# A change to a kernel

A Trainium2 kernel in raw Bass. Each change is traced through the code before it is run; then its result is given, and at the end why.

## The inputs

The reference program's inputs, by name, type and shape:

~~~text
x: float32 [128, 64, 128]
ctx_1024: float32 [128, 64, 128]
mask_BxS2_ik0: int32 [128, 64]
mask_BxSxS2_bf1: bool [128, 64, 64]
L0_xattn_Wq: float32 [128, 128]
L0_xattn_bq: float32 [128]
L0_xattn_Wk: float32 [128, 128]
L0_xattn_bk: float32 [128]
L0_xattn_Wv: float32 [128, 128]
L0_xattn_bv: float32 [128]
L0_xattn_Wo: float32 [128, 128]
L0_xattn_bo: float32 [128]
L0_ffn_Wr: float32 [128, 16]
L0_ffn_br: float32 [16]
L0_ffn_W1: float32 [16, 128, 256]
L0_ffn_b1: float32 [16, 256]
L0_ffn_W2: float32 [16, 256, 128]
L0_ffn_b2: float32 [16, 128]
L1_xattn_Wq: float32 [128, 128]
L1_xattn_Wkv: float32 [128, 256]
L1_xattn_Wo: float32 [128, 128]
L1_ffn_up: float32 [8, 256, 128]
L1_ffn_gate: float32 [8, 256, 128]
L1_ffn_down: float32 [8, 128, 256]
L1_ffn_router: float32 [8, 128]
L1_ffn_w_up_s: float32 [256, 128]
L1_ffn_w_gate_s: float32 [256, 128]
L1_ffn_w_down_s: float32 [128, 256]
~~~

## The kernel

This version passes the check below. Parts that the changes do not touch are left out, as marked.

~~~python
from contextlib import ExitStack
import concourse.bass as bass
from concourse import mybir
F32 = mybir.dt.float32
BF16 = mybir.dt.bfloat16
I32 = mybir.dt.int32
U32 = mybir.dt.uint32
U8 = mybir.dt.uint8
ALU = mybir.AluOpType
ACT = mybir.ActivationFunctionType
AX = mybir.AxisListType
P = 128
B, S, C = 128, 64, 128
TILES = B * S // P
GROUPS = TILES // 2
GT = 2 * P
# ... lines 17 to 19 left out
H0, D0 = 16, 8
PAIRS = H0 // 2
STRIPS = 4
PER = H0 // STRIPS
# ... lines 24 to 30 left out
def needed(count):
    return not isinstance(count, int) or count > 0
def settle(eng, passed):
    eng.sem_inc(passed, 1)
def within(t, n):
    return not isinstance(t, int) or 0 <= t < n
# ... lines 37 to 43 left out
def opening(nc, A, R):
    n = TILES // X_CHUNKS
    with ExitStack() as ctx:
        sem = lambda name: R.semaphore(nc, "op_" + name)
# ... lines 48 to 57 left out
        first = [(R.w0[n][:, :], A["a0_" + n]) for n in ("wk", "wq", "wv", "wo")]
        first += [(R.bv[:, :], A["a0_bv"]), (R.bq[:, :], A["a0_bq"]), (R.bk[:, :], A["a0_bk"]), (R.pad_i[:, :], A["pad"])]
        first += [(R.bo[:, u, :], A["a0_bo"].partition_broadcast(P)) for u in range(2)]
        later = [(R.w1[n][:, :], A["a1_" + n]) for n in ("wq", "wk", "wv", "wo")]
        for tag, (wr, br) in R.router.items():
            later += [(wr[:, :], A[tag + "_wr"]), (br[:, :], A[tag + "_br"].partition_broadcast(P))]
# ... lines 64 to 66 left out
        def _(sp):
            for c in range(X_CHUNKS):
                tiles = slice(c * n, (c + 1) * n)
                if c == 1:
                    for g in range(2):
                        sp.dma_start(R.ctxT[:, g, :], A["ctxT"][:, GT * g:GT * (g + 1)]).then_inc(R.ctx_first[g], 16)
# ... lines 73 to 82 left out
        def _(pool):
# ... lines 84 to 86 left out
            chained(1, pool.memset(R.ident[:, :], 0.0))
            chained(2, pool.affine_select(out=R.ident[:, :], in_=R.ident[:, :], compare_op=ALU.not_equal, fill=1.0,
# ... lines 89 to 95 left out
            for s in range(STRIPS):
                rows = slice(s * P // STRIPS, (s + 1) * P // STRIPS)
                for c in range(2):
                    first_row = c * P // STRIPS
                    chained(9 + 4 * s + 2 * c, pool.affine_select(
                        out=R.causal[rows, c, :], in_=R.causal[rows, c, :], compare_op=ALU.is_ge, fill=BIG,
                        base=first_row, pattern=[[-1, S]], channel_multiplier=1))
                    chained(10 + 4 * s + 2 * c, pool.affine_select(
                        out=R.pick[rows, c, :], in_=R.pick[rows, c, :], compare_op=ALU.not_equal, fill=1.0,
                        base=first_row, pattern=[[-1, S]], channel_multiplier=1))
            chained(25, pool.iota(R.count[:, :], pattern=[[1, R.count.shape[1]]], base=0, channel_multiplier=0))
            chained(26, pool.memset(R.vx0[:, :, :, :, :, :], 0.0))
            for h in range(2):
                rows = slice(h * S, (h + 1) * S)
                chained(27 + h, pool.memset(R.vx0[rows, :, :, :, h, D0], 1.0))
        @block.tensor
        def _(pe):
            pe.wait_ge(spread_ready, 1)
            pe.matmul(ps_b[:, 0:P], bvs[:, :], R.w0["wo"][:, :], start=True, stop=True).then_inc(bias_done, 1)
        @block.vector
        def _(dve):
# ... lines 117 to 124 left out
            dve.tensor_scalar(R.sharp[:, :], R.pad_i[:, :], 0, D0 ** -0.5, ALU.not_equal, ALU.mult).then_inc(sharp_made, 1)
# ... lines 126 to 130 left out
class Deviations:
    def __init__(self, nc, ctx, R, tag, first, last):
        sem = lambda name: R.semaphore(nc, f"{tag}_{name}")
        self.R, self.tiles = R, slice(first, last)
        self.half = ctx.enter_context(nc.sbuf_tensor(tag + "_half", [P, last - first], F32))
        self.link, self.var_done, self.sd_done, self.ready = sem("link"), sem("var_done"), sem("sd_done"), sem("rstd_ready")
        self.away_ready = sem("away_ready")
    def first_half(self, dve):
        R, half, link, t = self.R, self.half, self.link, self.tiles
        mean = lambda k: R.stats[:, t, 3 * k + 1]
        m2 = lambda k: R.stats[:, t, 3 * k + 2]
        dve.tensor_tensor(R.mean[:, t], mean(0), mean(1), ALU.add).then_inc(link, 1)
        dve.tensor_tensor(half[:, :], mean(0), mean(1), ALU.subtract).then_inc(link, 1)
        dve.tensor_tensor(R.rstd[:, t], m2(0), m2(1), ALU.add).then_inc(link, 1)
        dve.wait_ge(link, 3)
        dve.tensor_scalar(R.mean[:, t], R.mean[:, t], 0.5, None, ALU.mult).then_inc(link, 1)
        dve.tensor_tensor(half[:, :], half[:, :], half[:, :], ALU.mult).then_inc(link, 1)
        dve.tensor_scalar(R.rstd[:, t], R.rstd[:, t], 1.0 / C, None, ALU.mult).then_inc(link, 1)
        dve.wait_ge(link, 6)
        dve.scalar_tensor_tensor(R.rstd[:, t], half[:, :], 0.25, R.rstd[:, t], ALU.mult, ALU.add).then_inc(self.var_done, 1)
    def second_half(self, dve):
        R, t = self.R, self.tiles
        dve.wait_ge(self.sd_done, 1)
        dve.reciprocal(R.rstd[:, t], R.rstd[:, t]).then_inc(self.ready, 1)
        dve.wait_ge(self.ready, 1)
        dve.scalar_tensor_tensor(R.away[:, t], R.mean[:, t], -1.0, R.rstd[:, t], ALU.mult, ALU.mult).then_inc(self.away_ready, 1)
    def on_scalar(self, act):
        t = self.tiles
        act.wait_ge(self.var_done, 1)
        act.activation(self.R.rstd[:, t], self.R.rstd[:, t], ACT.Sqrt, bias=self.R.eps[:, 0:1]).then_inc(self.sd_done, 1)
def layer0_attention(nc, A, R, N):
    NT, NG, E = TILES, GROUPS, N.experts
    CHUNKS = [8] * 6 + [4] * 4
    FIRST = [sum(CHUNKS[:c]) for c in range(len(CHUNKS) + 1)]
    LATE = 3
    CHOOSES = {FIRST[c + 1] // 2 - 1 + LATE: c for c in range(len(CHUNKS))}
    RANKED = [i + 2 if i < NG else i + 1 for i in CHOOSES]
    PLACES = [i + 1 if i < NG else i for i in RANKED]
    LAST = NG + LATE
    assert FIRST[-1] == NT
    def place(G):
        return slice(2 * G - max(f for f in FIRST if f <= 2 * G), 2 * G + 2 - max(f for f in FIRST if f <= 2 * G))
    def passes(body, first=0, last=LAST):
        for i in range(first, last + 1):
            body(i // 2, i % 2, i // 2)
    with ExitStack() as ctx:
        sb = lambda name, shape, dt=F32: ctx.enter_context(nc.sbuf_tensor("a0_" + name, shape, dt))
        ps = lambda name, shape: ctx.enter_context(nc.psum_tensor("a0_" + name, shape, F32))
        sem = lambda name: R.semaphore(nc, "a0_" + name)
        x_sb, ident, w = R.x, R.ident, R.w0
        ctxT = R.ctxT
        xn, xnT = sb("xn", [P, 2, C]), sb("xnT", [P, GT])
        qx, kb, kx = sb("qx", [P, 2, GT]), sb("kb", [P, 2, GT]), sb("kx", [P, 2, PER, GT])
        vx = R.vx0
        mx, rec = sb("mx", [P, 2, H0]), sb("rec", [P, 2, H0])
        pr = sb("pr", [P, 2, H0, S])
        prT = sb("prT", [P, 2, PAIRS, P])
        ao, aoT = sb("ao", [P, 2, H0, D0]), sb("aoT", [P, GT])
        K = Ranks(nc, ctx, A, R, N, max(CHUNKS))
        DEV = Deviations(nc, ctx, R, "n0b", TILES // X_CHUNKS, TILES)
        (wr, br) = R.router["f0"]
        st, mv = sb("st", [P, 4, 6]), sb("mv", [P, 4, 2])
        var, rstd, minus, away = (sb(n, [P, 4]) for n in ("var", "rstd", "minus", "away"))
        xnT2 = sb("xnT2", [P, GT])
        ps_s = ps("ps_s", [P, STRIPS, 512])
        ps_t = ps("ps_t", [P, PAIRS, P])
        ps_p = ps("ps_p", [P, 512])
        ps_o = ps("ps_o", [P, 512])
        o_cols = ps_o[:, 0:2 * H0 * (D0 + 1)].rearrange("p (u h c) -> p u h c", u=2, c=D0 + 1)
        l_ps = ps_o[:, 2 * H0 * (D0 + 1):2 * H0 * (D0 + 1) + 2 * E]
        y_ps = ps_o[:, 0:GT].rearrange("p (u c) -> p u c", u=2)
        first_rank = 2 * H0 * (D0 + 1) + 2 * E
        rank_ps = ps_o[:, first_rank:first_rank + (max(CHUNKS) + 1) * E].rearrange("p (t e) -> p t e", e=E)
        v_ps = ps_p[:, GT:2 * GT].rearrange("p (b j d) -> p b j d", b=4, d=D0)
        loaded = [sem(f"loaded{g}") for g in range(2)]
        passed, ones_made, earlier_made, zeros_made = sem("passed"), sem("ones_made"), sem("earlier_made"), sem("zeros_made")
        st0_done, slots_done, table_ready = sem("st0_done"), sem("slots_done"), sem("table_ready")
        xn_ready, xb_done, xk_done, xnT_ready, kb_ready = (sem(n) for n in ("xn_ready", "xb_done", "xk_done", "xnT_ready", "kb_ready"))
        kx_cleared, kx_loaded = sem("kx_cleared"), [sem(f"kx_loaded{g}") for g in range(2)]
        qv_done, qv_ready = sem("qv_done"), sem("qv_ready")
        s_done, mx_done, d_ready, p_ready = sem("s_done"), sem("mx_done"), sem("d_ready"), sem("p_ready")
        t_done, t_evac, o_done = sem("t_done"), sem("t_evac"), sem("o_done")
        rec_done, ao_ready, aoT_done, aoT_ready = sem("rec_done"), sem("ao_ready"), sem("aoT_done"), sem("aoT_ready")
        y_done, x_done = sem("y_done"), sem("x_done")
        st_done, ag_done, var_ready, rstd_ready = sem("st_done"), sem("ag_done"), sem("var_ready"), sem("rstd_ready")
        away2_ready = sem("away2_ready")
        rT_done, rT_ready, l_done, l_ready = (sem(n) for n in ("rT_done", "rT_ready", "l_done", "l_ready"))
        n = TILES // X_CHUNKS
        block = ctx.enter_context(nc.Block(no_gpsimd_drain=True))
        @block.sync
        def _(sp):
            def load(G, g):
                sp.wait_ge(qv_done, G - 1)
                sp.dma_start(ctxT[:, g, :], A["ctxT"][:, GT * G:GT * (G + 1)]).then_inc(loaded[g], 16)
            def spread(G, g):
                sp.wait_ge(kb_ready, G + 1)
                if needed(G - 1):
                    sp.wait_ge(s_done, G - 1)
                for j in range(PER):
                    rows = slice(j, P, PER)
                    sp.dma_start(kx[rows, g, j, :], kb[rows, g, :]).then_inc(kx_loaded[g], 16)
            for place, data in R.later_loads:
                sp.dma_start(place, data).then_inc(R.later_loaded, 16)
            sp.wait_ge(kx_cleared, 1)
            for G in range(NG):
                spread(G, G % 2)
                if G + 2 < NG:
                    load(G + 2, G % 2)
            K.load_weights(sp, shared=False)
            sp.wait_ge(R.later_loaded, 16 * R.later)
            sp.wait_ge(zeros_made, 1)
            K.clear_tails(sp, R.zeros[:, :, :], N.experts // 2)
        @block.gpsimd
        def _(pool):
            def bias(G):
                pool.wait_ge(xn_ready, 2 * G + 2)
                settle(pool, passed)
                pool.tensor_tensor(x_sb[:, bass.ds(2 * G, 2), :], x_sb[:, bass.ds(2 * G, 2), :], R.bo[:, :, :], ALU.add).then_inc(xb_done, 1)
            def inverse(D):
                pool.wait_ge(ag_done, D + 1)
                settle(pool, passed)
                if needed(D):
                    pool.wait_ge(K.kept, 2 * D)
                pool.tensor_scalar(var[:, :], mv[:, :, 1], EPS, None, ALU.add).then_inc(var_ready, 1)
                pool.tensor_scalar(minus[:, :], mv[:, :, 0], -1.0, None, ALU.mult).then_inc(var_ready, 1)
                pool.wait_ge(var_ready, 2 * D + 2)
                settle(pool, passed)
                pool.tensor_tensor(rstd[:, :], var[:, :], R.minus_half[:, :], ALU.pow).then_inc(rstd_ready, 1)
                pool.wait_ge(rstd_ready, D + 1)
                settle(pool, passed)
                pool.tensor_tensor(away[:, :], minus[:, :], rstd[:, :], ALU.mult).then_inc(away2_ready, 1)
            pool.memset(kx[:, :, :, :], 0.0).then_inc(kx_cleared, 1)
            pool.memset(R.vx1[:, :, :, :], 0.0).then_inc(ones_made, 1)
            pool.memset(R.ones[:, :], 1.0).then_inc(ones_made, 1)
            pool.wait_ge(ones_made, 2)
            for h in range(2):
                pool.memset(R.vx1[h * S:(h + 1) * S, :, :, P + h], 1.0).then_inc(ones_made, 1)
            pool.wait_ge(ones_made, 4)
            pool.affine_select(out=R.earlier[:, :], in_=R.ones[:, :], compare_op=ALU.is_gt, fill=0.0,
                               base=0, pattern=[[1, P]], channel_multiplier=-1).then_inc(earlier_made, 1)
            pool.wait_ge(earlier_made, 1)
            pool.memset(R.kx1[:, :, :, :], 0.0).then_inc(earlier_made, 1)
            pool.wait_ge(earlier_made, 2)
# ... lines 274 to 277 left out
            def body(p, k, low):
                i = 2 * p + k
                if k == 1 and low >= 1 and within(i - LATE, NG):
# ... lines 281 to 303 left out
        def _(dve):
# ... lines 305 to 317 left out
            def scores(u):
                return ps_s[:, :, u * PER * S:(u + 1) * PER * S].rearrange("p s (j k) -> p s j k", j=PER)
# ... lines 320 to 323 left out
            def below(i, u):
# ... lines 325 to 327 left out
                peaks = mx[:, u, :].rearrange("p (s j a) -> p s j a", s=STRIPS, a=1).broadcast_to([P, STRIPS, PER, S])
                dve.tensor_tensor(pr[:, u, :, :].rearrange("p (s j) k -> p s j k", s=STRIPS), scores(u), peaks,
                                  ALU.subtract).then_inc(d_ready, 1)
            def shares(g):
                dve.wait_ge(o_done, g + 1)
                dve.reciprocal(rec[:, :, :], o_cols[:, :, :, D0]).then_inc(rec_done, 1)
                dve.wait_ge(rec_done, g + 1)
                dve.tensor_tensor(ao[:, :, :, :], o_cols[:, :, :, 0:D0],
                                  rec[:, :, :].rearrange("p u (h a) -> p u h a", a=1).broadcast_to([P, 2, H0, D0]),
                                  ALU.mult).then_inc(ao_ready, 1)
            def keep_logits(r):
                dve.wait_ge(l_done, r + 1)
                dve.tensor_tensor(K.logits[:, place(r), :], l_ps.rearrange("p (u e) -> p u e", u=2),
                                  br[:, :].rearrange("p (a e) -> p a e", a=1).broadcast_to([P, 2, E]), ALU.add).then_inc(l_ready, 1)
            def add_output(g):
                dve.wait_ge(y_done, g + 1)
                dve.wait_ge(xb_done, g + 1)
                dve.tensor_tensor(x_sb[:, bass.ds(2 * g, 2), :], y_ps, x_sb[:, bass.ds(2 * g, 2), :], ALU.add).then_inc(x_done, 1)
# ... lines 346 to 353 left out
            def body(p, k, low):
                i = 2 * p + k
                scored, added = within(i, NG), within(i - 1, NG)
                routed = 2 * low + k >= LATE and within(i - LATE, NG)
                if within(i - 2, NG):
                    statistics(i - 2, k)
                if k == 1 and routed:
# ... lines 361 to 370 left out
                if LATE < i <= NG + LATE:
                    dve.wait_ge(l_ready, i - LATE)
                    K.best_of(dve, 2 * (i - LATE - 1), place(i - LATE - 1))
# ... lines 374 to 383 left out
                if routed:
                    keep_logits(i - LATE)
# ... lines 386 to 398 left out
        def _(act):
# ... lines 400 to 407 left out
                    t = 2 * G + u
                    act.activation(xn[:, u, :], x_sb[:, t, :], ACT.Identity, scale=R.rstd[:, t:t + 1], bias=R.away[:, t:t + 1]).then_inc(xn_ready, 1)
            def second_norm(r, D, k):
                act.wait_ge(away2_ready, D + 1)
                for u in range(2):
                    m = 2 * (1 - k) + u
                    last = act.activation(K.xn_all[:, 2 * r + u, :], x_sb[:, 2 * r + u, :], ACT.Identity, scale=rstd[:, m:m + 1],
                                          bias=away[:, m:m + 1])
                last.then_inc(K.kept, 1)
            def keys(G, g):
                if needed(G // 2):
                    act.wait_ge(kx_loaded[g], 16 * PER * (G // 2))
                act.activation(kb[:, g, :], ps_p[:, GT:2 * GT], ACT.Identity, bias=R.bk[:, 0:1]).then_inc(kb_ready, 1)
            def turned(G):
                act.wait_ge(xk_done, G + 1)
                act.activation(xnT[:, :], ps_p[:, 0:GT], ACT.Copy).then_inc(xnT_ready, 1)
            def qv(G, g):
                act.wait_ge(qv_done, G + 1)
                for e in range(2):
                    rows = slice(e * S, (e + 1) * S)
                    act.activation(vx[rows, g, :, :, e, 0:D0], v_ps[rows], ACT.Copy)
                act.activation(qx[:, g, :], ps_p[:, 0:GT], ACT.Identity, bias=R.bq[:, 0:1]).then_inc(qv_ready, 1)
            def weigh(i, u):
                act.wait_ge(d_ready, 2 * i + u + 1)
                settle(act, passed)
                act.activation(pr[:, u, :, :], pr[:, u, :, :], ACT.Exp, scale=R.sharp[:, bass.ds(2 * i + u, 1)]).then_inc(p_ready, 1)
            def evacuate(i, u):
                for half in range(2):
                    js = slice(4 * half, 4 * half + 4)
                    act.wait_ge(t_done, 4 * i + 2 * u + half + 1)
                    act.activation(prT[:, u, js, :], ps_t[:, js, :], ACT.Copy).then_inc(t_evac, 1)
            norm(0)
            turned(0)
            norm(1)
            keys(0, 0)
            qv(0, 0)
            DEV.on_scalar(act)
            def body(p, k, low):
                i = 2 * p + k
                routed = 2 * low + k >= LATE and within(i - LATE, NG)
                if within(i - 1, NG):
                    weigh(i - 1, 1)
                if within(i + 1, NG):
                    turned(i + 1)
                    keys(i + 1, 1 - k)
                if within(i - 1, NG):
                    evacuate(i - 1, 1)
                if within(i + 2, NG):
                    norm(i + 2)
                if routed and i <= NG + 1:
                    second_norm(i - LATE, p - 2 + k, k)
                if i == NG + 1:
                    second_norm(NG - 1, p - 1, 0)
                if within(i, NG):
# ... lines 462 to 468 stand in the diff
                if within(i + 1, NG):
                    qv(i + 1, 1 - k)
                if within(i, NG):
                    evacuate(i, 0)
            passes(body)
            act.wait_ge(zeros_made, 1)
            K.blank_rows(act, mybir.EngineType.Activation, R.zeros[:, :, :], N.experts // 2, N.experts)
        @block.tensor
        def _(pe):
            def proj_xk(G, g, use):
                if use == 0:
                    pe.wait_ge(R.ctx_first[g], 16)
                else:
                    pe.wait_ge(loaded[g], 16 * use)
                pe.wait_ge(xn_ready, 2 * G + 2)
                if needed(G):
                    pe.wait_ge(qv_ready, G)
                for u in range(2):
                    pe.transpose(ps_p[:, u * P:(u + 1) * P], xn[:, u, :], ident[:, :])
                pe.matmul(ps_p[:, GT:2 * GT], w["wk"][:, :], ctxT[:, g, :], start=True, stop=True).then_inc(xk_done, 1)
            def proj_qv(G, g):
                pe.wait_ge(xnT_ready, G + 1)
                pe.wait_ge(kb_ready, G + 1)
                for b in range(4):
                    for e in range(2):
                        pe.matmul(ps_p[e * S:(e + 1) * S, GT + b * S:GT + (b + 1) * S],
                                  ctxT[:, g, b * S:(b + 1) * S], w["wv"][:, e * S:(e + 1) * S], start=True, stop=True)
                pe.matmul(ps_p[:, 0:GT], w["wq"][:, :], xnT[:, :], start=True, stop=True).then_inc(qv_done, 1)
            def scores(i, g):
                pe.wait_ge(qv_ready, i + 1)
                pe.wait_ge(kx_loaded[g], 16 * PER * (i // 2 + 1))
                if needed(2 * i):
                    pe.wait_ge(d_ready, 2 * i)
                at = [(slice(32 * s, 32 * s + 32), slice(b * S, (b + 1) * S), s) for s in range(STRIPS) for b in range(2)]
                for c in range(2):
                    keys = slice(c * S // 2, S)
                    for rows, q, s in at:
                        hidden = R.causal[rows, c:c + 1, keys].broadcast_to([32, 2 * PER, keys.stop - keys.start])
                        pe.matmul(ps_s[q, s, :].rearrange("p (h k) -> p h k", k=S)[:, :, keys], R.pick[rows, c, :], hidden, start=(c == 0), stop=False,
                                  skip_group_check=True, tile_position=(rows.start, q.start))
                for u in range(2):
                    for rows, q, s in at:
                        tokens = slice(u * P + q.start, u * P + q.stop)
                        last = pe.matmul(ps_s[q, s, u * PER * S:(u + 1) * PER * S], qx[rows, g, tokens], kx[rows, g, :, tokens],
                                         start=False, stop=True, skip_group_check=True, tile_position=(rows.start, q.start))
                last.then_inc(s_done, 1)
# ... lines 515 to 521 stand in the diff
                    if u == 1:
                        pe.wait_ge(t_evac, 4 * i + half + 1)
                    for j in range(4 * half, 4 * half + 4):
                        last = pe.transpose(ps_t[:, j, :], pr[:, u, 2 * j:2 * j + 2, :].rearrange("p h k -> p (h k)"), ident[:, :])
                    last.then_inc(t_done, 1)
            def weighted(i, u, g):
                if u == 0 and needed(i):
                    pe.wait_ge(x_done, i)
                if u == 0 and needed(i + 1 - LATE):
                    pe.wait_ge(l_ready, i + 1 - LATE)
                for half in range(2):
                    pe.wait_ge(t_evac, 4 * i + 2 * u + half + 1)
                    for j in range(4 * half, 4 * half + 4):
                        for b in range(2):
                            rows = slice(b * S, (b + 1) * S)
                            last = pe.matmul(ps_o[rows, 144 * u + 18 * j:144 * u + 18 * j + 18], prT[:, u, j, rows],
                                             vx[:, g, 2 * u + b, j, :, :].rearrange("p e c -> p (e c)"), start=True, stop=True)
                if u == 1:
                    last.then_inc(o_done, 1)
            proj_xk(0, 0, 0)
            proj_qv(0, 0)
            proj_xk(1, 1, 0)
            def body(p, k, low):
                i = 2 * p + k
                r = i - LATE
                routed = 2 * low + k >= LATE and within(r, NG)
                if within(i, NG):
                    scores(i, k)
                if i - 1 in RANKED and not within(i - 1, NG):
                    pe.wait_ge(K.read, RANKED.index(i - 1) + 1)
                if within(i - 1, NG):
                    turn(i - 1, 1)
                    if i - 1 in RANKED:
                        pe.wait_ge(K.read, RANKED.index(i - 1) + 1)
                    weighted(i - 1, 0, 1 - k)
                    if i in RANKED:
                        K.rank_matmuls(pe, rank_ps, RANKED.index(i), CHUNKS[RANKED.index(i)])
                    weighted(i - 1, 1, 1 - k)
                if within(i + 1, NG):
                    proj_qv(i + 1, 1 - k)
# ... lines 562 to 568 stand in the diff
                    for u in range(2):
                        last = pe.transpose(ps_t[:, 4 + u, :], ao[:, u, :, :].rearrange("p h d -> p (h d)"), ident[:, :])
                    last.then_inc(aoT_done, 1)
                if within(i, NG):
                    turn(i, 0)
                if routed:
                    pe.wait_ge(rT_ready, r + 1)
                    if r == 0:
                        pe.wait_ge(R.later_loaded, 16 * R.later)
                        pe.wait_ge(earlier_made, 1)
                    if needed(r):
                        pe.wait_ge(l_ready, r)
                    if within(i - 1, NG):
                        pe.wait_ge(ao_ready, i)
                    else:
                        pe.wait_ge(x_done, NG)
                    if i in RANKED and i in PLACES and within(i - 1, NG):
                        pe.wait_ge(K.read, RANKED.index(i) + 1)
                    for v in range(2):
                        for half in range(2):
                            tokens = slice(half * S, (half + 1) * S)
                            last = pe.matmul(l_ps[tokens, v * E:(v + 1) * E], xnT2[:, v * P + half * S:v * P + (half + 1) * S], wr[:, :],
                                             start=True, stop=True)
                    last.then_inc(l_done, 1)
                if i in RANKED and not within(i - 1, NG):
                    pe.wait_ge(l_ready, min(r + 1, NG))
                    K.rank_matmuls(pe, rank_ps, RANKED.index(i), CHUNKS[RANKED.index(i)])
                if within(i - 1, NG):
                    pe.wait_ge(aoT_ready, i)
                    for u in range(2):
                        last = pe.matmul(y_ps[:, u, :], aoT[:, u * P:(u + 1) * P], w["wo"][:, :], start=True, stop=True)
                    last.then_inc(y_done, 1)
                if within(i + 2, NG):
                    proj_xk(i + 2, k, p + 1)
            passes(body)
            pe.wait_ge(slots_done, 1)
            for column in range(3):
                last = pe.matmul(ps_s[0:1, 0, column * P:(column + 1) * P], K.by_partition[:, column:column + 1], ident[:, :], start=True, stop=True)
            last.then_inc(table_ready, 1)
def layer1_attention(nc, A, R, N):
    NG, NB, K = GROUPS, 4, N.top
    AHEAD = 3
    with ExitStack() as ctx:
        sb = lambda name, shape, dt=F32: ctx.enter_context(nc.sbuf_tensor("a1_" + name, shape, dt))
        ps = lambda name, shape: ctx.enter_context(nc.psum_tensor("a1_" + name, shape, F32))
        sem = lambda name: R.semaphore(nc, "a1_" + name)
        w, kx, vx = R.w1, R.kx1, R.vx1
        got = sb("got", [P, 2 * NB, K, C])
        share = sb("share", [P, 2, TILES])
        comb, mv = sb("comb", [P, 2, 2, 6]), sb("mv", [P, 2, 2, 2])
        log_var, rstd = sb("log_var", [P, 2, 2]), sb("rstd", [P, 2, 2])
        ctxT = sb("ctxT", [P, NB, GT])
        mask = sb("mask", [P, NB, 2, S], U8)
        hide = sb("hide", [P, 2, 2, S])
        xn = sb("xn", [P, 2, C])
        xnT, qT = sb("xnT", [P, GT]), sb("qT", [P, 2, GT])
        mx = sb("mx", [P, 2, H1])
        pr = sb("pr", [P, 2, 2, H1, S])
        prT = sb("prT", [P, 2, P])
        rec = sb("rec", [P, 2, H1])
        ao, aoT = sb("ao", [P, 2, H1, D1]), sb("aoT", [P, GT])
        ps_xk, ps_qv, ps_s, ps_t, ps_o, ps_a, ps_y = (ps(n, [P, 512]) for n in ("xk", "qv", "s", "t", "o", "a", "y"))
        scores = ps_s[:, 0:2 * P].rearrange("p (u h k) -> p u h k", u=2, h=H1)
        out_cols = ps_o[:, 0:2 * (P + H1)].rearrange("p (u c) -> p u c", u=2)
        loaded = [sem(f"loaded{g}") for g in range(NB)]
        arrived = [sem(f"arrived{n}") for n in range(2 * NB)]
        share_link, e_ready, taken, comb_st = sem("share_link"), sem("e_ready"), sem("taken"), sem("comb_st")
        var_done, log_ready, rstd_ready = sem("var_done"), sem("log_ready"), sem("rstd_ready")
        hide_ready, passed = sem("hide_ready"), sem("passed")
        xn_ready, xk_done, xnT_ready, kx_ready = sem("xn_ready"), sem("xk_done"), sem("xnT_ready"), sem("kx_ready")
        qv_done, qv_ready, s_done, h_done, mx_done = (sem(n) for n in ("qv_done", "qv_ready", "s_done", "h_done", "mx_done"))
        d_ready, p_ready, t_done, prT_ready, o_done = (sem(n) for n in ("d_ready", "p_ready", "t_done", "prT_ready", "o_done"))
        rec_done, ao_ready, aoT_done, aoT_ready, y_done = (sem(n) for n in ("rec_done", "ao_ready", "aoT_done", "aoT_ready", "y_done"))
        x_done, st_done = sem("x_done"), sem("st_done")
        block = ctx.enter_context(nc.Block(no_gpsimd_drain=True))
        @block.sync
        def _(sp):
            def body(i):
                for g in range(NB):
                    G = NB * i + g
                    if needed(G - NB + 1):
                        sp.wait_ge(hide_ready, G - NB + 1)
                    if needed(G - NB + 1):
                        sp.wait_ge(qv_done, G - NB + 1)
                    sp.dma_start(ctxT[:, g, :], A["ctxT"][:, bass.ds(GT * G, GT)]).then_inc(loaded[g], 16)
                    sp.dma_start(mask[:, g, :, :], A["mask"].rearrange("(t p) k -> p t k", p=P)[:, bass.ds(2 * G, 2), :]).then_inc(loaded[g], 16)
            rounds(sp, body, NG // NB, last=0)
# ... lines 656 to 666 left out
        def _(dve):
# ... lines 668 to 711 left out
            def body(i):
                for g in range(NB):
                    G = NB * i + g
                    coming = (G + AHEAD, (g + AHEAD) % NB, i + (g + AHEAD) // NB)
                    if within(G, NG):
# ... lines 717 to 720 left out
                        for u in range(2):
                            hb = hide[:, g % 2, u, :].rearrange("p (a k) -> p a k", a=1).broadcast_to([P, H1, S])
# ... lines 723 to 727 left out
                    if within(G, NG):
                        dve.wait_ge(mx_done, G + 1)
                        flat = lambda t: t.rearrange("p u h k -> p (u h) k")
                        dve.tensor_tensor(flat(pr[:, g % 2, :, :, :]), flat(pr[:, g % 2, :, :, :]),
                                          mx[:, :, :].rearrange("p u (h a) -> p (u h) a", a=1).broadcast_to([P, 2 * H1, S]), ALU.subtract).then_inc(d_ready, 1)
# ... lines 733 to 736 left out
                    if within(G - 2, NG):
# ... lines 738 to 740 left out
                        dve.tensor_tensor(R.x[:, t, :], ps_y[:, 0:GT].rearrange("p (u c) -> p u c", u=2), R.x[:, t, :], ALU.add).then_inc(x_done, 1)
# ... lines 742 to 744 left out
                    if within(G - 1, NG):
                        if needed(G):
                            dve.wait_ge(o_done, G)
                        dve.reciprocal(rec[:, :, :], out_cols[:, :, P:P + H1]).then_inc(rec_done, 1)
                        if needed(G):
                            dve.wait_ge(rec_done, G)
                        for u in range(2):
                            rb = rec[:, u, :].rearrange("p (h a) -> p h a", a=1).broadcast_to([P, H1, D1])
                            last = dve.tensor_tensor(ao[:, u, :, :], out_cols[:, u, 0:P].rearrange("p (h d) -> p h d", h=H1), rb, ALU.mult)
                        last.then_inc(ao_ready, 1)
# ... lines 755 to 767 left out
        def _(act):
# ... lines 769 to 773 left out
            def xk(G, m):
                act.wait_ge(xk_done, G + 1)
                act.activation(xnT[:, :], ps_xk[:, 0:GT], ACT.Copy).then_inc(xnT_ready, 1)
                for h in range(H1):
                    rows = slice(h * D1, (h + 1) * D1)
                    last = act.activation(kx[rows, m, h, :], ps_xk[rows, GT:2 * GT], ACT.Copy)
                last.then_inc(kx_ready, 1)
            def qv(G, g):
                act.wait_ge(qv_done, G + 1)
                act.activation(qT[:, g % 2, :], ps_qv[:, 0:GT], ACT.Copy)
                for h in range(H1):
                    rows = slice(h * S, (h + 1) * S)
                    last = act.activation(vx[rows, g, :, h * D1:(h + 1) * D1],
                                          ps_qv[rows, GT:2 * GT].rearrange("p (b d) -> p b d", b=4), ACT.Copy)
# ... lines 788 to 801 left out
            def body(i):
                for g in range(NB):
# ... lines 804 to 808 left out
                    if within(G - 2, NG):
                        if needed(G - 1):
                            act.wait_ge(aoT_done, G - 1)
                        act.activation(aoT[:, :], ps_a[:, 0:GT], ACT.Copy).then_inc(aoT_ready, 1)
                    if within(G - 1, NG):
                        if needed(G):
                            act.wait_ge(t_done, G)
                        act.activation(prT[:, :, :], ps_t[:, 0:GT].rearrange("p (u q) -> p u q", u=2), ACT.Copy).then_inc(prT_ready, 1)
# ... lines 817 to 826 left out
        def _(pe):
            def proj_xk(G, g, use):
# ... lines 829 to 832 left out
                for u in range(2):
                    pe.transpose(ps_xk[:, u * P:(u + 1) * P], xn[:, u, :], R.ident[:, :])
                pe.matmul(ps_xk[:, GT:2 * GT], w["wk"][:, :], ctxT[:, g, :], start=True, stop=True).then_inc(xk_done, 1)
            def proj_q(G):
# ... lines 837 to 839 left out
                pe.matmul(ps_qv[:, 0:GT], w["wq"][:, :], xnT[:, :], start=True, stop=True)
            def proj_v(G, g):
                for b in range(4):
                    for h in range(H1):
                        last = pe.matmul(ps_qv[h * S:(h + 1) * S, GT + b * S:GT + (b + 1) * S],
                                         ctxT[:, g, b * S:(b + 1) * S], w["wv"][:, h * S:(h + 1) * S], start=True, stop=True)
# ... lines 846 to 850 left out
            def body(i):
                for g in range(NB):
                    G, m = NB * i + g, g % 2
                    if within(G, NG):
# ... lines 855 to 858 left out
                        for u in range(2):
                            for b in range(2):
                                q = slice(u * P + b * S, u * P + (b + 1) * S)
                                last = pe.matmul(ps_s[b * S:(b + 1) * S, u * P:(u + 1) * P], qT[:, m, q], kx[:, m, :, q], start=True, stop=True)
                        last.then_inc(s_done, 1)
                    if within(G - 2, NG):
                        if needed(G - 1):
                            pe.wait_ge(ao_ready, G - 1)
                        for u in range(2):
                            last = pe.transpose(ps_a[:, u * P:(u + 1) * P], ao[:, u, :, :].rearrange("p h d -> p (h d)"), R.ident[:, :])
                        last.then_inc(aoT_done, 1)
                    if within(G - 1, NG):
                        if needed(G):
                            pe.wait_ge(p_ready, G)
                        for u in range(2):
                            last = pe.transpose(ps_t[:, u * P:(u + 1) * P], pr[:, 1 - m, u, :, :].rearrange("p h k -> p (h k)"), R.ident[:, :])
# ... lines 875 to 877 left out
                    if within(G - 2, NG):
                        if needed(G - 1):
                            pe.wait_ge(aoT_ready, G - 1)
                        if needed(G - 2):
                            pe.wait_ge(x_done, G - 2)
                        for u in range(2):
                            last = pe.matmul(ps_y[:, u * P:(u + 1) * P], aoT[:, u * P:(u + 1) * P], w["wo"][:, :], start=True, stop=True)
# ... lines 885 to 887 left out
                    if within(G - 1, NG):
                        if needed(G):
                            pe.wait_ge(prT_ready, G)
                        if needed(G - 1):
                            pe.wait_ge(ao_ready, G - 1)
                        for u in range(2):
                            for b in range(2):
                                rows = slice(b * S, (b + 1) * S)
# ... lines 896 to 916 left out
class Routing:
    REGION = B * S + SLOT
    def __init__(self, nc, ctx, tag, experts, top, width, final=False):
        sb = lambda name, shape, dt=F32: ctx.enter_context(nc.sbuf_tensor(f"{tag}_{name}", shape, dt))
# ... lines 921 to 942 left out
class Ranks:
    def __init__(self, nc, ctx, A, R, N, most):
        sb = lambda name, shape, dt=F32: ctx.enter_context(nc.sbuf_tensor(f"{N.tag}r_{name}", shape, dt))
        sem = lambda name: R.semaphore(nc, f"{N.tag}r_{name}")
        E, K = N.experts, N.top
        self.nc, self.A, self.R, self.N, self.links = nc, A, R, N, 0
        self.xn_all = sb("xn_all", [P, TILES, N.row]) if N.final else N.xn_all
# ... lines 950 to 965 left out
        self.chosen_ready, self.ranked, self.read, self.routed = (sem(n) for n in ("chosen_ready", "ranked", "read", "routed"))
# ... lines 967 to 1000 left out
    def send(self, pool, c, first, last):
        N = self.N
        pool.wait_ge(self.routed, c + 1)
        pool.wait_ge(self.kept, (last + 1) // 2)
        for t in range(first, last):
            for k in range(N.top):
                pool.indirect_dma_start(N.rows_in, bass.IndirectOffsetOnAxis(ap=N.pos_i[:, k, t:t + 1], axis=0),
                                        self.xn_all[:, t, :], None).then_inc(self.sent, 16)
    def rank_matmuls(self, pe, rank_ps, c, n):
        pe.wait_ge(self.chosen_ready, c + 1)
        E, chosen = self.N.experts, self.chosen
# ... lines 1012 to 1024 left out
        step, R, N, E = self.step, self.R, self.N, self.N.experts
# ... lines 1026 to 1053 left out
    def places(self, dve, c, first, n):
# ... lines 1055 to 1059 left out
        dve.sem_inc(self.routed, 1)
# ... lines 1061 to 1063 left out
    def starts(self, dve):
        E, N = self.N.experts, self.N
# ... lines 1066 to 1092 left out
        N, E, pair, used = self.N, self.N.experts, self.by_partition, self.used
# ... lines 1094 to 1120 left out
def route_and_share(nc, A, R, N):
    E = N.experts
# ... lines 1123 to 1126 left out
    with ExitStack() as ctx:
        sb = lambda name, shape, dt=F32: ctx.enter_context(nc.sbuf_tensor(f"f1r_{name}", shape, dt))
        ps = lambda name, shape: ctx.enter_context(nc.psum_tensor(f"f1r_{name}", shape, F32))
        sem = lambda name: R.semaphore(nc, f"f1r_{name}")
        wr, br = R.router["f1"]
        K = Ranks(nc, ctx, A, R, N, CHUNK)
        D = Deviations(nc, ctx, R, "n3", 0, TILES)
        rows = K.xn_all
        blank, ids = sb("blank", [P, SLOT // P, FINAL_ROW]), sb("ids", [P, TILES], I32)
        xnT = sb("xnT", [P, RING, FOUR])
        hg, hT = sb("hg", [P, 2, HALVES, GT]), sb("hT", [P, 2, HALVES, GT])
        ps_x, ps_l, ps_r, ps_y = (ps(n, [P, 512]) for n in ("ps_x", "ps_l", "ps_r", "ps_y"))
        ps_g, ps_u = [ps(f"ps_g{m}", [P, HALVES, GT]) for m in range(2)], [ps(f"ps_u{m}", [P, HALVES, GT]) for m in range(2)]
# ... lines 1140 to 1142 left out
        l_done, l_ready = sem("l_done"), sem("l_ready")
# ... lines 1144 to 1152 left out
        def _(pool):
# ... lines 1154 to 1158 left out
            pool.memset(blank[:, :, 2 * C:2 * C + 1], float(B * S)).then_inc(blank_ready, 1)
# ... lines 1160 to 1163 left out
        def _(act):
# ... lines 1165 to 1169 left out
            def turned(a):
# ... lines 1171 to 1173 left out
                act.activation(xnT[:, a % RING, :], ps_x[:, :], ACT.Copy).then_inc(xT_ready, 1)
# ... lines 1175 to 1188 left out
        def _(dve):
# ... lines 1190 to 1194 left out
            for G in range(GROUPS + 1):
                m = G % 2
                if G < STEPS:
                    dve.wait_ge(l_done, G + 1)
                    at = 4 * G % CHUNK
                    dve.tensor_tensor(K.logits[:, at:at + 4, :], ps_l[:, 0:4 * E].rearrange("p (u e) -> p u e", u=4),
                                      br[:, :].rearrange("p (a e) -> p a e", a=1).broadcast_to([P, 4, E]), ALU.add).then_inc(l_ready, 1)
# ... lines 1202 to 1207 left out
                if G > 0:
                    t = slice(2 * G - 2, 2 * G)
                    dve.wait_ge(y_done, G)
                    dve.tensor_tensor(rows[:, t, C:2 * C], ps_y[:, 0:GT].rearrange("p (u c) -> p u c", u=2), R.x[:, t, :], ALU.add).then_inc(K.kept, 1)
# ... lines 1212 to 1214 left out
                if G in CHOSEN_AT:
                    dve.wait_ge(l_ready, G + 1)
# ... lines 1217 to 1227 left out
        def _(pe):
            def turn(a):
# ... lines 1230 to 1232 left out
                for u in range(4):
                    last = pe.transpose(ps_x[:, u * P:(u + 1) * P], rows[:, 4 * a + u, 0:C], R.ident[:, :])
                last.then_inc(xT_done, 1)
            def router(a):
                pe.wait_ge(xT_ready, a + 1)
                if needed(a):
                    pe.wait_ge(l_ready, a)
                for u in range(4):
                    for half in range(2):
                        tokens = slice(half * S, (half + 1) * S)
                        last = pe.matmul(ps_l[tokens, u * E:(u + 1) * E], xnT[:, a % RING, u * P + half * S:u * P + (half + 1) * S], wr[:, :],
                                         start=True, stop=True)
                last.then_inc(l_done, 1)
            def gate_and_up(G):
                m, at = G % 2, G % 2 * GT
# ... lines 1248 to 1250 left out
                for bank, column in ((ps_g[m], FF), (ps_u[m], 0)):
                    for j in range(HALVES):
                        last = pe.matmul(bank[:, j, :], N.ws[:, column + j * P:column + (j + 1) * P], xnT[:, G // 2 % RING, at:at + GT],
# ... lines 1254 to 1266 left out
            for G in range(GROUPS + 1):
# ... lines 1268 to 1275 left out
                if G == LAST_RANK + 4:
                    pe.wait_ge(slots_done, 1)
                    for column in range(2):
                        last = pe.matmul(ps_r[0:1, column * P:(column + 1) * P], K.by_partition[:, column:column + 1], R.ident[:, :],
# ... lines 1280 to 1283 left out
def experts(nc, A, R, N, gated, out=None):
# ... lines 1285 to 1290 left out
    with ExitStack() as ctx:
        sb = lambda name, shape, dt=F32: ctx.enter_context(nc.sbuf_tensor(f"{tag}e_{name}", shape, dt))
        ps = lambda name, shape: ctx.enter_context(nc.psum_tensor(f"{tag}e_{name}", shape, F32))
        sem = lambda name: R.semaphore(nc, f"{tag}e_{name}")
# ... lines 1295 to 1338 left out
        def _(pool):
            clear_stale(pool, R)
            def scatter(i):
                for n in range(NB):
                    J = NB * i + n
                    pool.wait_ge(y_ready, J + 1)
                    for u in range(wide(J)):
                        pool.indirect_dma_start(rows_of_out, bass.IndirectOffsetOnAxis(ap=ids[:, n, u:u + 1], axis=0), y[:, n, u, :], None,
                                                bounds_check=B * S - 1, oob_is_err=False).then_inc(stored[n], 16)
            def store(i, summed):
                rows = table(N.slot_out[0:1, bass.ds(NB * i, NB)], NB, mybir.EngineType.Pool, N.last_out)
                for n in range(NB):
# ... lines 1351 to 1353 left out
                    if summed and n % 2 == 1:
                        t = bass.ds(NB * i + n - 1, 2)
                        pool.tensor_tensor(R.x[:, t, :], R.x[:, t, :], N.xn_all[:, t, :], ALU.add).then_inc(x2_done, 1)
# ... lines 1357 to 1422 left out
        def _(act):
            def turned(J, m):
# ... lines 1425 to 1428 left out
                act.activation(xT[:, m, 0:size], ps_x[m][:, 0:size], ACT.Copy).then_inc(xT_ready, 1)
# ... lines 1430 to 1448 left out
        def _(pe):
            def turn(J, n, use):
# ... lines 1451 to 1454 left out
                for u in range(wide(J)):
                    last = pe.transpose(ps_x[m][:, u * P:(u + 1) * P], x[:, n, u, 0:C], R.ident[:, :])
# ... lines 1457 to 1485 left out
class Resident:
    def __init__(self, nc, ctx, A):
        sb = lambda name, shape, dt=F32: ctx.enter_context(nc.sbuf_tensor(name, shape, dt))
# ... lines 1489 to 1492 left out
        self.ident = sb("ident", [P, P])
        self.index_i = sb("index_i", [P, 1], I32)
        self.eps, self.hidden = sb("eps", [P, 1]), sb("hidden", [P, 1])
        self.pick, self.causal = sb("pick", [P, 2, S], BF16), sb("causal", [P, 2, S], BF16)
        self.zeros = sb("zeros", [P, SLOT // P, C])
        self.earlier, self.ones = sb("earlier", [P, P], BF16), sb("ones", [P, P], BF16)
        self.count = sb("count", [P, TILES * P * 2 // SLOT + E0], I32)
        self.w0 = {n: sb("w0" + n, [P, P]) for n in ("wq", "wk", "wv", "wo")}
        self.w1 = {n: sb("w1" + n, [P, P]) for n in ("wq", "wk", "wv", "wo")}
# ... lines 1502 to 1506 left out
        self.vx0 = sb("vx0", [P, 2, 4, PAIRS, 2, D0 + 1])
        self.ctxT = sb("ctxT", [P, 2, GT])
        self.kx1 = sb("kx1", [P, 2, H1, GT])
# ... lines 1510 to 1514 left out
def host_layout(I):
    import numpy as np
    t = lambda a: np.ascontiguousarray(np.asarray(a).T)
    by_strip = np.arange(C).reshape(STRIPS, PER, D0).transpose(0, 2, 1).reshape(C)
    r = lambda a, *s: np.ascontiguousarray(np.asarray(a)).reshape(*s)
    a = {
        "x": np.ascontiguousarray(r(I["x"], TILES, P, C).transpose(1, 0, 2)),
        "ctxT": t(r(I["ctx_1024"], B * S, C)),
        "pad": t(r(I["mask_BxS2_ik0"], TILES, P)),
        "a0_wq": t(np.asarray(I["L0_xattn_Wq"])[by_strip]), "a0_wk": t(np.asarray(I["L0_xattn_Wk"])[by_strip]), "a0_wo": t(I["L0_xattn_Wo"]),
        "a0_wv": r(t(I["L0_xattn_Wv"]).reshape(C, PAIRS, 2, D0).transpose(0, 2, 1, 3), C, C),
        "a0_bq": r(np.asarray(I["L0_xattn_bq"])[by_strip], C, 1), "a0_bk": r(np.asarray(I["L0_xattn_bk"])[by_strip], C, 1), "a0_bo": r(I["L0_xattn_bo"], 1, C),
        "a0_bv": r(I["L0_xattn_bv"], C, 1),
        "mask": r(I["mask_BxSxS2_bf1"], B * S, S).view(np.uint8),
# ... lines 1529 to 1544 left out
def program(nc, A, out):
    with ExitStack() as ctx:
        R = Resident(nc, ctx, A)
        opening(nc, A, R)
        with ExitStack() as layer:
            N = Routing(nc, layer, "f0", E0, 2, FF + HALVES * C + HALVES + C)
            with ExitStack() as rows:
                N.xn_all = rows.enter_context(nc.sbuf_tensor("f0_xn_all", [P, TILES, C], F32))
# ... lines 1553 to 1567 left out
def kernel(**inputs):
# ... lines 1569 to 1576 left out
    return result.transpose(1, 0, 2).reshape(B, S, C)
~~~

## The check

Each version is built for the chip and then run in the instruction-level simulator with its race detector on. The run must end, and the outputs must be finite and agree with the reference within bounds. A version can fail by a data race, a semaphore race, a deadlock, NaN or inf, wrong values, a read of memory that it has not written, or a refusal by the build. The simulator fills memory that was never written with NaN and refuses most reads of bytes that still belong to an earlier tile. The race detector takes semaphore waits and drains, with what follows from them, as order. Queue order serves between TensorE's matmuls and transposes, except in the row-tile case below; on another engine it does not order a compute instruction's write after an earlier compute instruction's read, whatever the distance. It also counts as data races, when nothing orders them, two engines on one PSUM bank and 32-partition quadrant, reads included; two matmuls from different row tiles of one tiling mode into one bank and quadrant; and two Pool instructions in which different Q7 cores both read or both write the same 16 partitions, the cores being counted from each operand's start partition. A wait on an engine's compute instruction covers its earlier compute instructions. Most reads of SBUF or PSUM bytes last written under another tensor's name are refused, padding included.

## Change 1, to the kernel above

~~~diff
--- before.py
+++ after.py
@@ -462,7 +462,7 @@
                     weigh(i, 0)
                 if routed:
                     act.wait_ge(rT_done, i - LATE + 1)
-                    act.activation(xnT2[:, :], ps_t[:, 0:2, :].rearrange("p v q -> p (v q)"), ACT.Copy).then_inc(rT_ready, 1)
+                    act.activation(xnT2[:, :], ps_t[:, 6:8, :].rearrange("p v q -> p (v q)"), ACT.Copy).then_inc(rT_ready, 1)
                 if within(i - 1, NG):
                     act.wait_ge(aoT_done, i)
                     act.activation(aoT[:, :], ps_t[:, 4:6, :].rearrange("p v q -> p (v q)"), ACT.Copy).then_inc(aoT_ready, 1)
@@ -515,7 +515,7 @@
             def turn(i, u):
                 pe.wait_ge(p_ready, 2 * i + u + 1)
                 for half in range(2):
-                    if u == 0 and half == 0 and needed(i - LATE + 1):
+                    if u == 0 and half == 1 and needed(i - LATE + 1):
                         pe.wait_ge(rT_ready, i - LATE + 1)
                     if u == 0 and half == 1 and needed(i):
                         pe.wait_ge(aoT_ready, i)
@@ -562,7 +562,7 @@
                 if routed:
                     pe.wait_ge(K.kept, r + 1)
                     for v in range(2):
-                        last = pe.transpose(ps_t[:, v, :], K.xn_all[:, 2 * r + v, :], ident[:, :])
+                        last = pe.transpose(ps_t[:, 6 + v, :], K.xn_all[:, 2 * r + v, :], ident[:, :])
                     last.then_inc(rT_done, 1)
                 if within(i - 1, NG):
                     pe.wait_ge(ao_ready, i)
~~~

### Trace

1. Hunk 1 (ACT): the rT copy into `xnT2` reads `ps_t[:, 6:8, :]` instead of `ps_t[:, 0:2, :]`; semaphores `rT_done` and `rT_ready` are unchanged. Hunk 2 (PE, `turn`): the `rT_ready` wait moves from half 0 to half 1, still only for u == 0. Hunk 3 (PE): the two routed transposes write `ps_t[:, 6 + v, :]` instead of `ps_t[:, v, :]`.

2. Banks. `ps_t = ps("ps_t", [P, PAIRS, P])` holds 8 × 128 fp32, which is 4096 bytes per partition, or two 2 KiB banks. Columns j = 0..3 fill the first and j = 4..7 the second. The routed pair used to lie in the first bank and the ao pair (`ps_t[:, 4 + u, :]`) in the second. Now j = 6, 7 and j = 4, 5 share the second bank. Bytes stay disjoint, shapes match (2 × 128 = GT columns), and writer and reader both moved to 6:8, so the values themselves agree.

3. Does the routed transpose overwrite shares that are not yet evacuated? In body i, `turn(i - 1, 1)` fills j = 4..7 last, and ACT's `evacuate(i - 1, 1)` reads them. Before the routed block PE runs `weighted(i - 1, 1, 1 - k)`, which waits `t_evac` up to 4(i-1) + 2 + 1 + 1 = 4i. For i = 3 that is 12, all four evacuations of i = 2. The read is ordered before the write.

4. Does half 0 of `turn(i, 0)` still need the moved wait? It writes j = 0..3 in the first bank, and the rT copy no longer reads there. Half 1 writes j = 4..7 and now waits `rT_ready` ≥ i - 2 and `aoT_ready` ≥ i. For i = 3 these are 1 and 3; for i = 63, 61 and 63. Both copies of that body are covered, so turn itself is safe.

5. What lies between the routed transposes and that wait on PE? First trip i = 3, r = 0: PE waits `K.kept` ≥ 1, transposes into j = 6, 7 and increments `rT_done` to 1. Then, under `if within(i - 1, NG)`, it waits `ao_ready` ≥ 3 and transposes `ao` into j = 4, 5. Meanwhile ACT passes `act.wait_ge(rT_done, 1)` and reads j = 6, 7. The question is whether the ao write and the rT read are ordered, since they share one bank in all four quadrants.

6. The only wait in that gap is `pe.wait_ge(ao_ready, i)`. `ao_ready` comes from DVE `shares(i - 1)`, which waits `o_done` ≥ i, incremented by PE's `weighted(i - 1, 1)` before the routed transposes. Nothing printed on that path reads `rT_ready`.

7. Could ACT's copy be implied through another route? On ACT the rT copy comes after `weigh(i, 0)`, so `p_ready` does not cover it. The next copy on ACT is aoT, which itself waits `aoT_done` ≥ i and so follows the ao transposes. The logits matmuls wait `rT_ready` ≥ r + 1, but PE issues them after the ao transposes; therefore `l_done`, and `keep_logits(r)` behind it, come too late as well. Parts of the DVE body are left out, but no printed line has DVE wait on `rT_ready`.

8. The pair is thus unordered: a TensorE write of `ps_t[:, 4 + u, :]` against a ScalarE read of `ps_t[:, 6:8, :]`. The Trainium skill's PSUM page says two engines on one bank and quadrant collide even at disjoint columns, and that the chip does not arbitrate. The check counts this as a data race.

9. Other trips. At i = 33, r = 30, the same two blocks run with no additional wait. At i = 64, r = 61, `within(63, 64)` still holds, so the pair occurs once more. At i = 65 and 66 there is no ao transpose, and the routed copy stands alone. The next body's routed transpose follows the logits wait `rT_ready` ≥ r + 1, which orders the old read before it.

10. Could the run stop earlier by deadlock? The moved wait needs ACT's rT copy, which needs `rT_done`, issued earlier on PE in the same body. The aoT copy follows on ACT with `aoT_done` also earlier on PE. There is no cycle.

11. Weighing: values, coverage and progress hold. The fault is the missing order between the ao transposes and the rT copy in the second bank of `ps_t`, first met at i = 3 and independent of a particular schedule, because no semaphore path joins the two. The forecast is a data race through a PSUM bank conflict.

Verdict before the run: it fails with a data race (chance of passing: 4 in 100).

### Result

The version failed with a data race.

~~~text
PsumBankConflict: PSUM bank conflict (core 0): Activation READ(a0_ps_t) and the earlier PE WRITE(a0_ps_t) both use PSUM bank 5, partitions 0-31, and nothing orders them: the earlier instruction is PE instruction #345 and engine Activation is only synchronized with PE instructions through #343.
Prior Instruction I-4497 :  PE Matmult out=[dt.float32@a0_ps_t_set+640:[[1024, 128], [1, 128]]] in=[dt.float32@ident_set:[[128, 128], [1, 128]], dt.float32@a0_ao_set+128:[[256, 128], [1, 128]]] start_tensor_calc=True stop_tensor_calc=True is_transpose=True tile_size=(128, 128) tile_position=(0, 0)  update:S[a0_aoT_done]++1
Current Instruction I-3049 : ACT Activation wait:S[a0_rT_done]>=1 out=[dt.float32@a0_xnT2_set:[[256, 128], [1, 256]]] in=[dt.float32@a0_ps_t_set+768:[[1024, 128], [1, 256]], 0, 1, 0] func=ActivationFunctionType.Copy  update:S[a0_rT_ready]++1
~~~

## Trying a fix

Step 8 found this fault: PE #345 writes `ps_t` from element 640 (j = 5), Activation, synchronized only through #343, reads from 768 (j = 6), both in bank 5. PE must wait for that read's `rT_ready` before the ao transposes, keeping columns 6:8.

~~~diff
--- before.py
+++ after.py
@@ -567,4 +567,6 @@
                 if within(i - 1, NG):
                     pe.wait_ge(ao_ready, i)
+                    if routed:
+                        pe.wait_ge(rT_ready, r + 1)
                     for u in range(2):
                         last = pe.transpose(ps_t[:, 4 + u, :], ao[:, u, :, :].rearrange("p h d -> p (h d)"), ident[:, :])
~~~

Count r + 1 is exactly the copy of this body's routed pair, so both ao transposes follow it; unrouted bodies have no such pair. The new risk is a cycle, but ACT makes the rT copy before its aoT copy, and the later logits wait already needed the same count. The waits already there, those in `weighted` and on `aoT_ready` among them, order the other uses of the second bank. Left-out DVE lines leave a small doubt. Chance of passing: 93 in 100.

The patched version passed the check.

The run confirms that `pe.wait_ge(rT_ready, r + 1)` closes the conflict and brings no deadlock in the simulator; the patched version was not run on a chip. It cures the fault and keeps columns 6:8. It gives up the overlap of the ao transposes with `weigh(i, 0)` and the rT copy. It also takes back the freedom that hunk 2 gave: half 0 of `turn(i, 0)` again follows the rT copy, since PE has already waited for it. The moved `rT_ready` wait in `turn` now repeats that count; no run tested its removal.

## Why change 1 failed

The rule concerns bank and 32-partition quadrant, not bytes: a TensorE write and a ScalarE read there need an order even at disjoint columns. The check and the Trainium skill's PSUM page both state it. In the passing kernel the routed pair sat in columns 0 and 1, the other bank.

A run on a chip could go wrong as well (not run): the page reports an error and wrong data when such accesses overlap.

The trace in hindsight. The forecast was right, by the true cause. Steps 5 to 8 decided it.

TILES = 128 × 64 / 128 = 64, so NG = GROUPS = 32. Step 4's "for i = 63, 61 and 63" is false: the last turn is i = 31, with waits 29 and 31. Step 9's "At i = 33, r = 30, the same two blocks run" is false: `within(32, 32)` fails, so no `ao` transpose runs. Its "`within(63, 64)` still holds" is false too: the last pair is i = 32, r = 29. Its "i = 65 and 66" should be 33 and 34.

Step 7 noted left-out DVE lines; the message settles that doubt, since nothing orders the pair. The patched version also bears out step 10's order on ACT: PE can wait for the rT copy before the `ao` transposes without a cycle.

To carry over. When a change moves a PSUM region to other columns, recompute its bank and check that waits or drains order each other engine's access to that bank and quadrant against it, even where the columns are disjoint.
